# A change to a kernel

A Trainium2 kernel in Tile for eight cores. Each change is traced through the code before it is run; then its result is given, and at the end why.

## The inputs

From the reference program:

~~~python
kernel_name = 'mk_adj_preln_d2_adj_r2_f6cdd2'
_drawn_inputs = setup_float32
def setup_float32(seed: int=0):
    np.random.seed(seed)
    _w = jnp.asarray
    def _rec_inputs():
        import jax
        import jax.numpy as jnp
        _gk = jax.random.key(0)
        x = -0.000929 + 1 * jax.random.normal(jax.random.fold_in(_gk, 1), (8192, 128), jnp.float32)
        _a = jax.random.bernoulli(jax.random.fold_in(_gk, 2), 0.000976562, (8192, 8192))
        _a = jnp.logical_or(_a, jnp.eye(8192, dtype=bool))
        _af = _a.astype(jnp.float32)
        adj = _af
        return (x, adj)
    x, adj = _rec_inputs()
    def _L0_gnn_setup():
        import jax, jax.numpy as jnp
        import numpy as np
        N = 4096
        D = 128
        EPS = 1e-07
        NEG = -1000000000.0
        key = jax.random.key(0)
        kx, ka, kb = jax.random.split(key, 3)
        x = jax.random.normal(kx, (N, D), dtype=jnp.float32)
        adj = jax.random.randint(ka, (N, N), 0, 2).astype(jnp.float32)
        adj = adj.at[jnp.arange(N), jnp.arange(N)].set(1.0)
        beta = jax.random.uniform(kb, (1,), dtype=jnp.float32)
        return {'x': x, 'adj': adj, 'beta': beta}
    _L0_gnn_all = _L0_gnn_setup()
    _L0_gnn_in = {k: v for k, v in _L0_gnn_all.items() if k in ('beta',)}
    del _L0_gnn_all
    def _L1_gnn_setup():
        import jax, jax.numpy as jnp
        import numpy as np
        K = 2
        NEG = -9000000000000000.0
        N, C, CO = (3072, 128, 128)
        def _ln(x, g, b, eps=1e-05):
            m = x.mean(-1, keepdims=True)
            v = ((x - m) ** 2).mean(-1, keepdims=True)
            return (x - m) / jnp.sqrt(v + eps) * g + b
        key = jax.random.key(0)
        ks = jax.random.split(key, 6)
        x = jax.random.normal(ks[0], (N, C), jnp.float32)
        adj = (jax.random.uniform(ks[1], (N, N)) < 0.01).astype(jnp.float32)
        ff0_w = jax.random.normal(ks[2], (K, C, C), jnp.float32) / np.float32(np.sqrt(C))
        ff1_w = jax.random.normal(ks[3], (K, CO, C), jnp.float32) / np.float32(np.sqrt(C))
        attn_w = jax.random.normal(ks[4], (K, 2 * C), jnp.float32) / np.float32(np.sqrt(2 * C))
        return dict(x=x, adj=adj, ff0_w=ff0_w, ff1_w=ff1_w, attn_w=attn_w, g1=jnp.ones((C,), jnp.float32), b1=jnp.zeros((C,), jnp.float32), g2=jnp.ones((C,), jnp.float32), b2=jnp.zeros((C,), jnp.float32))
    _L1_gnn_all = _L1_gnn_setup()
    _L1_gnn_in = {k: v for k, v in _L1_gnn_all.items() if k in ('ff0_w', 'ff1_w', 'attn_w', 'g1', 'b1', 'g2', 'b2')}
    del _L1_gnn_all
    return {'x': x, 'adj': adj, 'L0_gnn_beta': _L0_gnn_in['beta'], 'L1_gnn_ff0_w': _L1_gnn_in['ff0_w'], 'L1_gnn_ff1_w': _L1_gnn_in['ff1_w'], 'L1_gnn_attn_w': _L1_gnn_in['attn_w'], 'L1_gnn_g1': _L1_gnn_in['g1'], 'L1_gnn_b1': _L1_gnn_in['b1'], 'L1_gnn_g2': _L1_gnn_in['g2'], 'L1_gnn_b2': _L1_gnn_in['b2']}
def setup_float32(seed=0):
    import zlib
    import numpy as np
    out = dict(_drawn_inputs(seed))
    spreads = {'L1_gnn_g1': (1.0, 0.2),
     'L1_gnn_b1': (0.0, 0.1),
     'L1_gnn_g2': (1.0, 0.2),
     'L1_gnn_b2': (0.0, 0.1)}
    factors = {}
    for name, (base, spread) in spreads.items():
        noise = np.random.default_rng([zlib.crc32(name.encode()), seed]).standard_normal(out[name].shape)
        drawn = base * np.exp(spread * noise) if base else spread * noise
        out[name] = jnp.asarray(drawn.astype(out[name].dtype))
    for name, factor in factors.items():
        out[name] = (out[name] * factor).astype(out[name].dtype)
    return out
def setup_inputs():
    return {k: jnp.asarray(v).astype(jnp.bfloat16) for k, v in setup_float32(0).items()}
~~~

## The kernel

This version passes the check below. Parts that the changes do not touch are left out, as marked.

~~~python
import numpy as np
import ml_dtypes
import concourse.bass as bass
import concourse.tile as tile
from concourse import mybir
from concourse.kernels.custom_comms.mesh import tile_mesh_allgather_device
BF = mybir.dt.bfloat16
F32 = mybir.dt.float32
I32 = mybir.dt.int32
A = mybir.AluOpType
AF = mybir.ActivationFunctionType
AX = mybir.AxisListType
PSUM = bass.MemoryType.PSUM
GROUPS = [list(range(8))]
N, D, T = 8192, 128, 8
W1C = 130
W2C = 132
def input_shard_spec():
    s = (("core_a", "core_b", "hbm"), None)
    return {"x": s, "adj": s}
def rsqrt(nc, pool, out, in_, add, tag):
    nc.vector.tensor_scalar(out=out, in0=in_, scalar1=add, scalar2=None, op0=A.add)
    nc.scalar.activation(out=out, in_=out, func=AF.Ln)
    nc.scalar.activation(out=out, in_=out, func=AF.Exp, scale=-0.5)
def ln_stats(nc, pool, src, tag):
    st = pool.tile([128, 6], F32, name=tag + "st")
    mv = pool.tile([128, 2], F32, name=tag + "mv")
    rs = pool.tile([128, 1], F32, name=tag + "rs")
    nc.vector.bn_stats(out=st[:], in_=src)
    nc.vector.bn_aggr(out=mv[:], in_=st[:])
    rsqrt(nc, pool, rs[:], mv[:, 1:2], 1e-5, tag)
    return mv[:, 0:1], rs[:]
class K:
    pass
def load_consts(tc, nc, pool, tp, psum, ins, k):
    w0 = tp.tile([128, 2, 128], BF, name="w0")
    w1 = tp.tile([128, 2, 128], BF, name="w1")
    nc.gpsimd.dma_start(out=w0[:], in_=ins["L1_gnn_ff0_w"][:, :, :].rearrange("k o c -> o k c"))
    nc.gpsimd.dma_start(out=w1[:], in_=ins["L1_gnn_ff1_w"][:, :, :].rearrange("k o c -> o k c"))
    raw = tp.tile([8, 128], BF, name="raw")
    nc.gpsimd.dma_start(out=raw[0:4, :], in_=ins["L1_gnn_attn_w"][:, :].rearrange("k (s c) -> (k s) c", s=2))
    for i, nm in enumerate(("g1", "b1", "g2", "b2")):
        nc.gpsimd.dma_start(out=raw[4 + i:5 + i, :], in_=ins["L1_gnn_" + nm][:].unsqueeze(0))
    pc = psum.tile([128, 512], F32, name="pc")
    nc.tensor.matmul(out=pc[:, 0:8], lhsT=raw[:, :], rhs=k.ident[0:8, 0:8], start=True, stop=True)
    col = tp.tile([128, 8], BF, name="col")
    colf = tp.tile([128, 8], F32, name="colf")
    nc.vector.tensor_copy(out=col[:], in_=pc[:, 0:8])
    nc.vector.tensor_copy(out=colf[:], in_=pc[:, 0:8])
    ones = tp.tile([128, 128], BF, name="ones")
    nc.vector.memset(ones[:], 1.0)
    k.onerow = pool.tile([1, 128], BF, name="onerow")
    nc.vector.memset(k.onerow[:], 1.0)
    bb1 = tp.tile([128, 2, 128], BF, name="bb1")
    nc.vector.tensor_scalar(out=bb1[:, 0, :], in0=ones[:], scalar1=colf[:, 5:6], scalar2=None, op0=A.mult)
    nc.vector.tensor_scalar(out=bb1[:, 1, :], in0=ones[:], scalar1=colf[:, 7:8], scalar2=None, op0=A.mult)
    k.w0g = pool.tile([128, 2, 128], BF, name="w0g")
    k.w1g = pool.tile([128, 2, 128], BF, name="w1g")
    k.c0 = pool.tile([128, 2, 128], F32, name="c0")
    k.c1 = pool.tile([128, 2, 128], F32, name="c1")
    for src, dst, cst, g, which in ((w0, k.w0g, k.c0, 4, 0), (w1, k.w1g, k.c1, 6, 1)):
        pw = psum.tile([128, 512], F32, name="pc")
        for h in range(2):
            nc.tensor.matmul(out=pw[:, 128 * h:128 * h + 128], lhsT=src[:, h, :], rhs=k.ident, start=True, stop=True)
        pw2 = pw[:, 0:256].rearrange("p (h c) -> p h c", h=2)
        wt = tp.tile([128, 2, 128], BF, name="wt%d" % which)
        nc.vector.tensor_copy(out=wt[:], in_=pw2)
        nc.vector.tensor_scalar(out=dst[:], in0=pw2, scalar1=colf[:, g:g + 1], scalar2=None, op0=A.mult)
        pb = psum.tile([128, 512], F32, name="pc")
        nc.tensor.matmul(out=pb[:, 0:256], lhsT=bb1[:, which, :], rhs=wt[:].rearrange("p h c -> p (h c)"), start=True, stop=True)
        nc.vector.tensor_copy(out=cst[:], in_=pb[:, 0:256].rearrange("p (h c) -> p h c", h=2))
    pv = psum.tile([128, 512], F32, name="pc")
    for h in range(2):
        nc.tensor.matmul(out=pv[:, 2 * h:2 * h + 2], lhsT=w0[:, h, :], rhs=col[:, 2 * h:2 * h + 2], start=True, stop=True)
    vraw = tp.tile([128, 4], BF, name="vraw")
    k.v = pool.tile([128, 4], BF, name="v")
    nc.vector.tensor_copy(out=vraw[:], in_=pv[:, 0:4])
    nc.vector.tensor_scalar(out=k.v[:], in0=pv[:, 0:4], scalar1=colf[:, 4:5], scalar2=None, op0=A.mult)
    ps = psum.tile([128, 512], F32, name="pc")
    nc.tensor.matmul(out=ps[:, 0:4], lhsT=bb1[:, 0, :], rhs=vraw[:], start=True, stop=True)
    k.vb = pool.tile([128, 4], F32, name="vb")
    nc.vector.tensor_copy(out=k.vb[:], in_=ps[:, 0:4])
    k.c1row = pool.tile([1, 2, 128], BF, name="c1row")
    nc.vector.tensor_copy(out=k.c1row[:], in_=k.c1[0:1, :, :])
def stage_a(tc, nc, pool, tp, ins, k):
    k.mine = pool.tile([128, T * W1S], BF, name="mine1")
    m3 = k.mine[:].rearrange("p (t w) -> p t w", t=T)
    st = tp.tile([128, T, 6], F32, name="ast")
    mv = tp.tile([128, T, 2], F32, name="amv")
    sq = tp.tile([128, T, 128], BF, name="asq")
    rs = tp.tile([128, T], F32, name="ars")
    uu = tp.tile([128, T], F32, name="auu")
    ri = tp.tile([128, T], F32, name="ari")
    u = tp.tile([128, T, 128], BF, name="au")
    k.n = pool.tile([128, T], F32, name="nrm")
    for t in range(T):
        nc.vector.bn_stats(out=st[:, t, :], in_=k.x[:, t, :])
    for t in range(T):
        nc.vector.bn_aggr(out=mv[:, t, :], in_=st[:, t, :])
    for t in range(T):
        nc.vector.tensor_scalar(out=u[:, t, :], in0=k.x[:, t, :], scalar1=mv[:, t, 0:1], scalar2=0.0, op0=A.subtract, op1=A.max)
    for t in range(T):
        nc.scalar.activation(out=sq[:, t, :], in_=u[:, t, :], func=AF.Square, accum_out=uu[:, t:t + 1])
    nc.vector.tensor_scalar(out=rs[:], in0=mv[:, :, 1], scalar1=1e-5, scalar2=None, op0=A.add)
    nc.vector.tensor_scalar(out=uu[:], in0=uu[:], scalar1=1e-30, scalar2=None, op0=A.max)
    nc.scalar.activation(out=rs[:], in_=rs[:], func=AF.Ln)
    nc.scalar.activation(out=uu[:], in_=uu[:], func=AF.Ln)
    nc.scalar.activation(out=ri[:], in_=uu[:], func=AF.Exp, scale=-0.5)
    nc.vector.tensor_tensor(out=rs[:], in0=uu[:], in1=rs[:], op=A.subtract)
    nc.scalar.activation(out=k.n[:], in_=rs[:], func=AF.Exp, scale=0.5)
    nc.vector.tensor_copy(out=m3[:, :, 128], in_=k.n[:])
    nc.vector.tensor_tensor(out=m3[:, :, 129], in0=k.n[:], in1=m3[:, :, 128], op=A.subtract)
    for t in range(T):
        nc.vector.tensor_scalar(out=m3[:, t, 0:128], in0=u[:, t, :], scalar1=ri[:, t:t + 1], scalar2=None, op0=A.mult)
def dense(tc, nc, ins, k, every1, own_out):
    adj = ins["adj"]
    pid = nc.partition_id()
    with tc.tile_pool(name="dp", bufs=1) as dp, tc.tile_pool(name="dq", bufs=1, space=PSUM) as dq:
        Am = dp.tile([128, N], BF, name="dA")
        h2o = dp.tile([128, T * 128], BF, name="dh2")
        x1o = dp.tile([128, T * 128], F32, name="dx1")
        sto = dp.tile([128, T * 4], F32, name="dst")
        mine2 = dp.tile([128, T * W2C], BF, name="dm2")
        e3 = every1[:].rearrange("p c (t w) -> p (c t) w", w=W1C)
        S = dp.tile([128, N], F32, name="dS")
        E = dp.tile([128, N], BF, name="dE")
        ET = dp.tile([128, 512], BF, name="dET")
        hT = dp.tile([128, N], BF, name="dhT")
        hi = dp.tile([128, 128], BF, name="dhi")
        hiT = dp.tile([128, 128], BF, name="dhiT")
        mx = dp.tile([128, 16], F32, name="dmx")
        nmx = dp.tile([128, 1], F32, name="dnmx")
        dn = dp.tile([128, 16], F32, name="ddn")
        den = dp.tile([128, 1], F32, name="dden")
        ni = dp.tile([128, 1], F32, name="dni")
        w = dp.tile([128, 512], F32, name="dw")
        am = dp.tile([128, 512], F32, name="dam")
        tmp = dp.tile([128, 128], F32, name="dtmp")
        x1 = dp.tile([128, 128], F32, name="dx")
        hb = dp.tile([128, 128], BF, name="dhb")
        xh = dp.tile([128, 128], BF, name="dxh")
        row = dp.tile([128, W2C], BF, name="drow")
        sf = dp.tile([128, 4], F32, name="dsf")
        pS = [dq.tile([128, 512], F32, name="dpS%d" % i) for i in range(2)]
        pN = dq.tile([128, 512], F32, name="dpN")
        pT = dq.tile([128, 512], F32, name="dpT")
        pV = dq.tile([128, 512], F32, name="dpV")
        pE = dq.tile([128, 512], F32, name="dpE")
        def softmax_t(dst_pv):
            for c in range(16):
                nc.vector.tensor_reduce(out=mx[:, c:c + 1], in_=S[:, 512 * c:512 * c + 512], axis=AX.X, op=A.max)
# ... lines 152 to 165 left out
        with tc.tile_pool(name="dv", bufs=1) as dv:
            V = dv.tile([128, 64, 128], BF, name="dV")
# ... lines 168 to 172 left out
            nall = dv.tile([128, 64], F32, name="dnall")
# ... lines 174 to 215 left out
        with tc.tile_pool(name="dw", bufs=1) as dw:
            every2 = dw.tile([128, 8, T * W2C], BF, name="dev2")
# ... lines 218 to 258 left out
AQ = 6
W1S = W1C
W2S = 260
WIN = 40
SR = 104
NG = 17
U16 = mybir.dt.int16
def sparse_consts(tc, nc, pool, tp, t1, ins, k):
    k.beta = pool.tile([128, 1], F32, name="beta")
    bb = tp.tile([128, 1], BF, name="betab")
    nc.sync.dma_start(out=bb[:], in_=ins["L0_gnn_beta"][:].unsqueeze(0).to_broadcast([128, 1]))
    nc.vector.tensor_copy(out=k.beta[:], in_=bb[:])
    bf = ml_dtypes.bfloat16
    i = np.arange(128)
    packed = np.zeros((128, 17), np.float32)
    packed[i, i % 16] = 2.0 ** (i // 16)
    packed[:, 16] = 1.0
    tri = (i[:, None] <= i[None, :]).astype(np.float32)
    dsc = np.diag(2.0 ** (i // 16))
    iota = np.concatenate([40 - np.arange(40), 1 + np.arange(40)])
    cat = np.concatenate([packed, tri, dsc, np.eye(128), np.broadcast_to(iota, (128, 80))], axis=1).astype(bf)
    tab = nc.inline_tensor(cat)
    k.cat = pool.tile([128, cat.shape[1]], BF, name="cat")
    nc.sync.dma_start(out=k.cat[:], in_=tab[:, :])
    k.packed = k.cat[:, 0:17]
    k.tri = k.cat[:, 17:145]
    k.dsc = k.cat[:, 145:273]
    k.ident = k.cat[:, 273:401]
    k.iota = k.cat[:, 401:481]
    bm = np.concatenate([np.broadcast_to((1 << (i // 16)).reshape(1, 128), (128, 128)), np.diag(1 << (i // 16))], axis=1).astype(np.int16)
    bt = nc.inline_tensor(bm)
    k.imask = t1.tile([128, 256], U16, name="imask")
    nc.gpsimd.dma_start(out=k.imask[:], in_=bt[:, :])
    k.bitm = k.imask[:, 0:128].rearrange("p (a b) -> p a b", a=8)
    k.eyem = k.imask[:, 128:256]
    no = np.ones((8, 8, 2, 32), np.float32)
    for c in range(8):
        for t in range(8):
            b = 8 * c + t
            no[c, t, b % 2, b // 2] = 0.0
    nt = nc.inline_tensor(no.reshape(8, 512).astype(bf))
    k.notown = t1.tile([128, T, 64], BF, name="notown")
    nc.gpsimd.dma_start(out=k.notown[:].rearrange("p t b -> p (t b)"), in_=nt[bass.ds(k.pid, 1), :].to_broadcast([128, 512]))
    k.eps = pool.tile([128, 1], F32, name="epsc")
    nc.gpsimd.memset(k.eps[:], 1e-5)
    k.nab = pool.tile([128, 1], F32, name="nab")
    nc.vector.tensor_scalar(out=k.nab[:], in0=k.beta[:], scalar1=-1.0, scalar2=None, op0=A.mult)
    nc.vector.tensor_tensor(out=k.nab[:], in0=k.nab[:], in1=k.beta[:], op=A.min)
def selcols(t, k, m, z):
    o = (32 * t + m) * SR + 64 * z
    return k.sel[:, o:o + 64]
def gather(nc, t, k, out, g, rhs):
    for z in range(2):
        for hf in range(2):
            m = 2 * g + hf
            nc.tensor.matmul(out=out[64 * hf:64 * hf + 64, :], lhsT=selcols(t, k, m, z), rhs=rhs(2 * m + z), start=z == 0, stop=z == 1, tile_position=(0, 64 * hf), skip_group_check=True)
def own_pairs(tc, nc, tp, psum, k):
    for c in range(2):
        pa = psum.tile([128, 512], F32, name="pc")
        for q in range(4):
            nc.tensor.matmul(out=pa[:, 128 * q:128 * q + 128], lhsT=k.hiT[:, 4 * c + q, :], rhs=k.hiTb[:, 4 * c + q, :], start=True, stop=True)
        nc.scalar.activation(out=k.Eown[:, 4 * c:4 * c + 4, :], in_=pa[:].rearrange("p (t i) -> p t i", t=4), func=AF.Exp)
        pd = psum.tile([128, 512], F32, name="pc")
        for q in range(4):
            nc.tensor.matmul(out=pd[:, 128 * q:128 * q + 128], lhsT=k.adg[:, 4 * c + q, :], rhs=k.dsc, start=True, stop=True)
        mo = k.M[:, 4 * c:4 * c + 4, 16, :]
        nc.vector.tensor_copy(out=mo, in_=pd[:].rearrange("p (t i) -> p t i", t=4))
        nc.vector.tensor_tensor(out=k.Eown[:, 4 * c:4 * c + 4, :], in0=k.Eown[:, 4 * c:4 * c + 4, :], in1=mo, op=A.mult)
        nc.vector.tensor_tensor(out=mo, in0=mo, in1=k.eyem.unsqueeze(1).to_broadcast([128, 4, 128]), op=A.max)
def front(tc, nc, t, k, fp, aq, pw, pf, adj):
    wsb = fp.tile([128, 64, 17], BF, name="wsb")
    for qd in range(4):
        a = []
        for e in range(2):
            a.append(aq.tile([128, 1024], BF, name="aq"))
            o = 2048 * qd + 1024 * e
            nc.sync.dma_start(out=a[e][:], in_=adj[t * 128:t * 128 + 128, o:o + 1024])
        p = pw.tile([128, 512], F32, name="pw")
        for b in range(16):
            nc.tensor.matmul(out=p[:, 17 * b:17 * b + 17], lhsT=a[b // 8][:, 128 * (b % 8):128 * (b % 8) + 128], rhs=k.packed, start=True, stop=True)
        nc.scalar.activation(out=wsb[:, 16 * qd:16 * qd + 16, :], in_=p[:, 0:272].rearrange("p (b w) -> p b w", w=17), func=AF.Copy)
    act = fp.tile([128, 2, 32], BF, name="act")
    nc.vector.scalar_tensor_tensor(out=act[:], in0=wsb[:, :, 16].rearrange("p (m z) -> p z m", z=2), scalar=0.0,
                                   in1=k.notown[:, t, :].rearrange("p (z m) -> p z m", z=2), op0=A.is_gt, op1=A.mult)
    af = act[:].rearrange("p z m -> p (z m)")
    pp = pw.tile([128, 512], F32, name="pw")
    nc.tensor.matmul(out=pp[:, 0:64], lhsT=k.tri, rhs=af, start=True, stop=True)
    posm = fp.tile([128, 64], BF, name="posm")
    nc.vector.tensor_tensor(out=posm[:], in0=pp[:, 0:64], in1=af, op=A.mult)
    nc.vector.tensor_copy(out=k.cnt[:, t, :], in_=pp[:, 0:64])
    px = k.pxp.tile([128, 64, 40], BF, name="px")
    nc.gpsimd.tensor_copy(out=px[:].rearrange("p (m z) s -> p z m s", z=2), in_=posm[:].rearrange("p (z m) -> p z m", z=2).unsqueeze(3).to_broadcast([128, 2, 32, 40]))
    sel = k.sel[:, t * 32 * SR:(t + 1) * 32 * SR].rearrange("p (m r) -> p m r", r=SR)[:, :, 24:104]
    nc.vector.tensor_tensor(out=sel, in0=px[:].rearrange("p (m z) s -> p m (z s)", z=2), in1=k.iota.unsqueeze(1).to_broadcast([128, 32, 80]), op=A.is_equal)
    pg = pf.tile([128, 512], F32, name="pf")
    for g in range(16):
        gather(nc, t, k, pg[:, 16 * g:16 * g + 16], g, lambda b: wsb[:, b, 0:16])
    gw = fp.tile([128, 16, 16], U16, name="gw")
    nc.vector.tensor_copy(out=gw[:], in_=pg[:, 0:256].rearrange("p (g w) -> p g w", w=16))
    nc.vector.tensor_tensor(out=k.M[:, t, 0:16, :].rearrange("p g (k w) -> p g k w", w=16), in0=gw[:].unsqueeze(2).to_broadcast([128, 16, 8, 16]),
                            in1=k.bitm.unsqueeze(1).to_broadcast([128, 16, 8, 16]), op=A.bitwise_and)
PIECES = ((0, 3), (3, 3), (6, 3), (9, 3), (12, 2), (14, 2))
def layer0(tc, nc, t, k, bp, pb, pm, e3):
    V = bp.tile([128, 16, W1S], BF, name="V")
    Vn = k.Vn[t % 2]
    GT = k.gtp.tile([128, 2048], BF, name="GT")
    E = bp.tile([128, 16, 128], BF, name="E")
    ns = bp.tile([128, 16], F32, name="ns")
    for g0, ng in PIECES:
        pv = pb.tile([128, 512], F32, name="pb")
# ... lines 369 to 376 left out
    for pc in range(4):
        pg = pb.tile([128, 512], F32, name="pb")
# ... lines 379 to 384 left out
    for pc in range(4):
        pS = pb.tile([128, 512], F32, name="pb")
# ... lines 387 to 393 left out
    po = pm.tile([128, 512], F32, name="po")
# ... lines 395 to 397 left out
    rd = bp.tile([128, 1], F32, name="rd")
    nc.vector.tensor_copy(out=k.den0[:, t:t + 1], in_=po[:, 128:129])
    nc.vector.reciprocal(out=rd[:], in_=po[:, 128:129])
    x1 = k.x1[:, t, :]
    nc.vector.scalar_tensor_tensor(out=x1, in0=po[:, 0:128], scalar=rd[:], in1=k.x[:, t, :], op0=A.mult, op1=A.add)
    st = bp.tile([128, 6], F32, name="st")
    mv = bp.tile([128, 2], F32, name="mv")
    mv2 = bp.tile([128, 2], F32, name="mv2")
    l1 = bp.tile([128, 4], F32, name="l1")
    u = bp.tile([128, 128], F32, name="u")
    nc.vector.bn_stats(out=st[:], in_=x1)
    nc.vector.bn_aggr(out=mv[:], in_=st[:])
    nc.scalar.activation(out=l1[:, 0:1], in_=mv[:, 1:2], func=AF.Ln, bias=k.eps[:])
    nc.vector.tensor_scalar(out=u[:], in0=x1, scalar1=mv[:, 0:1], scalar2=0.0, op0=A.subtract, op1=A.max)
    nc.vector.bn_stats(out=st[:], in_=u[:])
    nc.vector.bn_aggr(out=mv2[:], in_=st[:])
    nc.scalar.activation(out=l1[:, 2:3], in_=l1[:, 0:1], func=AF.Exp, scale=-1.0)
    nc.scalar.activation(out=l1[:, 1:2], in_=l1[:, 0:1], func=AF.Exp, scale=-0.5)
    nc.scalar.activation(out=l1[:, 3:4], in_=mv2[:, 1:2], func=AF.Ln, bias=k.eps[:], scale=l1[:, 2:3])
    nc.scalar.activation(out=l1[:, 3:4], in_=l1[:, 3:4], func=AF.Exp, scale=-0.5)
    nc.vector.tensor_tensor(out=l1[:, 3:4], in0=l1[:, 3:4], in1=l1[:, 1:2], op=A.mult)
    nc.gpsimd.tensor_scalar(out=k.h2[:, t, :], in0=u[:], scalar1=l1[:, 1:2], scalar2=None, op0=A.mult)
    row = k.mine2[:, t, :]
    xh = bp.tile([128, 128], BF, name="xh")
    nc.vector.tensor_scalar(out=xh[:], in0=u[:], scalar1=mv2[:, 0:1], scalar2=l1[:, 3:4], op0=A.subtract, op1=A.mult)
    nc.tensor.matmul(out=po[:, 129:257], lhsT=xh[:], rhs=k.ident, start=True, stop=True)
    xT = bp.tile([128, 128], BF, name="xT")
    nc.scalar.activation(out=xT[:], in_=po[:, 129:257], func=AF.Copy)
    nc.tensor.matmul(out=po[:, 257:261], lhsT=xT[:], rhs=k.v[:], start=True, stop=True)
    nc.tensor.matmul(out=po[:, 0:256], lhsT=xT[:], rhs=k.w0g[:].rearrange("p h c -> p (h c)"), start=True, stop=True)
    s4 = k.s4[:, t, :]
    nc.vector.tensor_tensor(out=s4, in0=po[:, 257:261], in1=k.vb[:], op=A.add)
    tz = s4.rearrange("p (h z) -> p z h", z=2)
    dx = bp.tile([128, 2], F32, name="dx")
    nc.scalar.activation(out=dx[:], in_=tz[:, 1, :], func=AF.Exp, scale=0.01)
    nc.scalar.activation(out=row[:, 258:260], in_=tz[:, 1, :], func=AF.Exp, scale=0.99)
    nc.scalar.activation(out=k.rcol[:, t, :], in_=tz[:, 0, :], func=AF.Exp, scale=-0.99)
    nc.scalar.activation(out=row[:, 256:258], in_=tz[:, 1, :], func=AF.Exp, scale=0.01)
    for h in range(2):
        nc.vector.tensor_scalar(out=row[:, 128 * h:128 * h + 128], in0=po[:, 128 * h:128 * h + 128], scalar1=dx[:, h:h + 1], scalar2=None, op0=A.mult)
def rows_r(tc, nc, k, t, pm):
    pr = pm.tile([128, 512], F32, name="pz")
    for h in range(2):
        nc.tensor.matmul(out=pr[:, 128 * h:128 * h + 128], lhsT=k.rcol[:, t, h:h + 1].to_broadcast([128, 128]), rhs=k.ident, start=True, stop=True)
    nc.scalar.activation(out=k.rb[:, t, :, :], in_=pr[:, 0:256].rearrange("p (h i) -> p h i", h=2), func=AF.Copy)
def layer1(tc, nc, t, k, bp, pb, pm, pzp, f3):
    V = bp.tile([128, NG, 2, 129], BF, name="V12")
    dq = bp.tile([128, NG, 4], BF, name="dq")
    nc.gpsimd.tensor_copy(out=dq[:, 16, :], in_=k.mine2[:, t, 256:260])
    pd = pm.tile([128, 512], F32, name="pd")
# ... lines 448 to 452 left out
    hc = bp.tile([128, 2, 128], BF, name="hc")
    nc.gpsimd.tensor_tensor(out=hc[:], in0=k.h2[:, t, :].unsqueeze(1).to_broadcast([128, 2, 128]), in1=k.c0[:], op=A.add)
    for pc in range(8):
        pv = pb.tile([128, 512], F32, name="pb")
# ... lines 457 to 459 left out
    W = []
    for h in range(2):
        qe = bp.tile([128, NG, 128], BF, name="qe")
        nc.gpsimd.tensor_copy(out=qe[:], in_=dq[:, :, 2 + h:3 + h].to_broadcast([128, NG, 128]))
        w = bp.tile([128, NG, 128], BF, name="W%d" % h)
# ... lines 465 to 467 left out
    att = bp.tile([128, 2, 128], F32, name="att")
    mv = bp.tile([128, 2, 2], F32, name="mv")
    rd = bp.tile([128, 2], F32, name="rd")
    st = bp.tile([128, 2, 6], F32, name="st")
    rs = bp.tile([128, 2], F32, name="rs")
    z = bp.tile([128, 2, 128], BF, name="z")
    zT = bp.tile([128, 2, 128], BF, name="zT")
    po = pm.tile([128, 512], F32, name="po")
    pz = pzp.tile([128, 512], F32, name="pz")
# ... lines 477 to 493 left out
    e = bp.tile([128, 2, 128], F32, name="e")
    y = bp.tile([128, 2, 128], F32, name="y")
    p2 = pz[:, 256:512].rearrange("p (h i) -> p h i", h=2)
    nc.scalar.activation(out=e[:], in_=p2, func=AF.Exp)
    nc.scalar.activation(out=y[:], in_=p2, func=AF.Relu)
    nc.vector.scalar_tensor_tensor(out=e[:], in0=e[:], scalar=1.0, in1=y[:], op0=A.min, op1=A.add)
    nc.gpsimd.tensor_tensor(out=y[:, 0, :], in0=e[:, 0, :], in1=e[:, 1, :], op=A.add)
    nc.vector.tensor_scalar(out=y[:, 0, :], in0=y[:, 0, :], scalar1=0.5, scalar2=-1.0, op0=A.mult, op1=A.add)
    nc.vector.tensor_tensor(out=k.send[t // 2][:, (t % 2) * 128:(t % 2) * 128 + 128], in0=y[:, 0, :], in1=k.x1[:, t, :], op=A.add)
def flags(tc, nc, k, pool):
    mx = pool.tile([128, 8], F32, name="fmx")
    f1 = pool.tile([128, 8], F32, name="ff")
    pr = pool.tile([128, T, 32], F32, name="fpair")
    ng = pool.tile([128, T * 4], F32, name="fneg")
    nc.vector.tensor_reduce(out=mx[:, 0:1], in_=k.cnt[:], axis=AX.XY, op=A.max)
    nc.vector.tensor_tensor(out=pr[:], in0=k.cnt[:, :, 0:32], in1=k.cnt[:, :, 32:64], op=A.add)
    nc.vector.tensor_reduce(out=mx[:, 1:2], in_=pr[:], axis=AX.XY, op=A.max)
    nc.vector.tensor_reduce(out=mx[:, 2:3], in_=k.s4[:], axis=AX.XY, op=A.max)
    nc.vector.tensor_scalar(out=ng[:], in0=k.s4[:].rearrange("p t w -> p (t w)"), scalar1=-1.0, scalar2=None, op0=A.mult)
    nc.vector.tensor_reduce(out=mx[:, 3:4], in_=ng[:], axis=AX.X, op=A.max)
    nc.vector.tensor_reduce(out=mx[:, 4:5], in_=k.den0[:], axis=AX.X, op=A.min)
    nc.vector.tensor_reduce(out=mx[:, 5:6], in_=k.n[:], axis=AX.X, op=A.min)
    nc.vector.tensor_copy(out=mx[:, 6:7], in_=k.nab[:])
    for c, (lim, op) in enumerate(((40.5, A.is_gt), (64.5, A.is_gt), (40.0, A.is_gt), (40.0, A.is_gt), (1e-30, A.is_lt), (0.9, A.is_lt), (-30.0, A.is_lt))):
        nc.vector.tensor_scalar(out=f1[:, c:c + 1], in0=mx[:, c:c + 1], scalar1=lim, scalar2=None, op0=op)
    nc.vector.tensor_reduce(out=k.fl[:], in_=f1[:, 0:7], axis=AX.X, op=A.max)
def kernel(tc, ins, outs):
# ... lines 521 to 524 left out
    with tc.tile_pool(name="per", bufs=1) as pool:
        k.fl = pool.tile([128, 1], F32, name="fl")
        flg = pool.tile([1, 1], I32, name="flg")
        k.send = [pool.tile([128, 258 if i == 0 else 256], BF, name="send%d" % i) for i in range(4)]
        fs = pool.tile([128, 1], BF, name="fs")
        onec = pool.tile([128, 1], BF, name="onec")
        nc.gpsimd.memset(onec[:], 1.0)
        with tc.tile_pool(name="mid", bufs=1) as mid:
            k.sel = mid.tile([128, T * 32 * SR + 24], BF, name="sel")
            k.M = mid.tile([128, T, NG, 128], U16, name="M")
            k.cnt = mid.tile([128, T, 64], BF, name="cnt")
            k.x1 = mid.tile([128, T, 128], F32, name="x1")
            k.h2 = mid.tile([128, T, 128], BF, name="h2")
            k.s4 = mid.tile([128, T, 4], F32, name="s4")
            k.den0 = mid.tile([128, T], F32, name="den0")
            k.rcol = mid.tile([128, T, 2], BF, name="rcol")
            k.mine2 = mid.tile([128, T, W2S], BF, name="mine2")
            with tc.tile_pool(name="t1", bufs=1) as t1, tc.tile_pool(name="fp", bufs=2) as fp, \
                    tc.tile_pool(name="aq", bufs=AQ) as aq, tc.tile_pool(name="pxp", bufs=1) as k.pxp, \
                    tc.tile_pool(name="pw", bufs=2, space=PSUM) as pw, tc.tile_pool(name="pf", bufs=1, space=PSUM) as pf, \
                    tc.tile_pool(name="pm", bufs=2, space=PSUM) as pm:
                k.hiT = t1.tile([128, T, 128], BF, name="hiT")
                k.Eown = t1.tile([128, T, 128], BF, name="Eown")
                k.hiTb = t1.tile([128, T, 128], BF, name="hiTb")
                k.hown = t1.tile([128, T, 129], BF, name="hown")
                k.adg = t1.tile([128, T, 128], BF, name="adg")
                every1 = t1.tile([128, 8, T * W1S], BF, name="every1")
                with tc.tile_pool(name="tp", bufs=1) as tp, tc.tile_pool(name="pp", bufs=2, space=PSUM) as psum:
                    nc.vector.memset(k.sel[:, 0:T * 32 * SR].rearrange("p (q r) -> p q r", r=SR)[:, :, 0:24], 0.0)
                    nc.vector.memset(k.sel[:, T * 32 * SR:T * 32 * SR + 24], 0.0)
                    k.Vn = [t1.tile([128, 16, 129], BF, name="Vn%d" % i) for i in range(2)]
                    for v in k.Vn:
                        nc.vector.memset(v[:, :, 128:129], 1.0)
                    k.pid = nc.partition_id()
                    k.x = pool.tile([128, T, 128], BF, name="x")
                    xr = ins["x"][:, :].rearrange("(t p) d -> p t d", p=128)
                    nc.sync.dma_start(out=k.x[:, 0:4, :], in_=xr[:, 0:4, :])
                    nc.sync.dma_start(out=k.x[:, 4:8, :], in_=xr[:, 4:8, :])
                    sparse_consts(tc, nc, pool, tp, t1, ins, k)
                    for t in range(T):
                        nc.gpsimd.dma_start(out=k.adg[:, t, :], in_=ins["adj"][t * 128:t * 128 + 128, bass.ds(k.pid * 1024 + t * 128, 128)])
                    stage_a(tc, nc, pool, tp, ins, k)
                    tile_mesh_allgather_device(tc, every1[:], k.mine[:], "R p f -> S p R f", replica_groups=GROUPS)
                    load_consts(tc, nc, pool, tp, psum, ins, k)
                    m3 = k.mine[:].rearrange("p (t w) -> p t w", t=T)
                    for c in range(2):
                        pt = psum.tile([128, 512], F32, name="pc")
                        for q in range(4):
                            nc.tensor.matmul(out=pt[:, 128 * q:128 * q + 128], lhsT=m3[:, 4 * c + q, 0:128], rhs=k.ident, start=True, stop=True)
                        p4 = pt[:].rearrange("p (t i) -> p t i", t=4)
                        nc.vector.tensor_copy(out=k.hiT[:, 4 * c:4 * c + 4, :], in_=p4)
                        nc.scalar.activation(out=k.hiTb[:, 4 * c:4 * c + 4, :], in_=p4, func=AF.Copy, scale=k.beta[:])
                    nc.gpsimd.memset(k.hown[:, :, 128:129], 1.0)
                    for t in range(T):
                        nc.scalar.activation(out=k.hown[:, t, 0:128], in_=m3[:, t, 0:128], func=AF.Copy, scale=k.n[:, t:t + 1])
                    own_pairs(tc, nc, tp, psum, k)
                e3 = every1[:].rearrange("p c (t w) -> p (c t) w", w=W1S)
                AHEAD = 3
                for t in range(AHEAD):
                    front(tc, nc, t, k, fp, aq, pw, pf, ins["adj"])
                with tc.tile_pool(name="bp", bufs=3) as bp, tc.tile_pool(name="gtp", bufs=2) as k.gtp, tc.tile_pool(name="pb", bufs=3, space=PSUM) as pb:
                    for t in range(T):
                        layer0(tc, nc, t, k, bp, pb, pm, e3)
                        if t + AHEAD < T:
                            front(tc, nc, t + AHEAD, k, fp, aq, pw, pf, ins["adj"])
            with tc.tile_pool(name="t2", bufs=1) as t2, tc.tile_pool(name="cp", bufs=2) as bp, \
                    tc.tile_pool(name="pm2", bufs=1, space=PSUM) as pm, tc.tile_pool(name="pz2", bufs=2, space=PSUM) as pzp, tc.tile_pool(name="pb2", bufs=4, space=PSUM) as pb:
                every2 = t2.tile([128, 8, T * W2S], BF, name="every2")
                k.rb = t2.tile([128, T, 2, 128], BF, name="rb")
                tile_mesh_allgather_device(tc, every2[:], k.mine2[:].rearrange("p t w -> p (t w)"), "R p f -> S p R f", replica_groups=GROUPS)
                f3 = every2[:].rearrange("p c (t w) -> p (c t) w", w=W2S)
                for t in range(T):
                    rows_r(tc, nc, k, t, pzp)
                with tc.tile_pool(name="flp", bufs=1) as flp:
                    flags(tc, nc, k, flp)
                nc.vector.tensor_copy(out=k.send[0][:, 256:257], in_=k.fl[:])
                nc.vector.memset(k.send[0][:, 257:258], 0.0)
                with tc.tile_pool(name="ev", bufs=2) as ev:
                    for t in range(T):
# ... lines 604 to 607 left out
                        every = ev.tile([128, 8, w], BF, name="every3")
# ... lines 609 to 613 left out
        with tc.tile_pool(name="pfl", bufs=1, space=PSUM) as pf:
            pfl = pf.tile([128, 512], F32, name="pfl")
# ... lines 616 to 618 left out
        with tc.If(fl > 0):
            with tc.tile_pool(name="fb", bufs=1) as fb:
                own_out = pool.tile([128, T * 128], BF, name="own_out")
                again = fb.tile([128, 8, T * W1C], BF, name="again")
                tile_mesh_allgather_device(tc, again[:], k.mine[:], "R p f -> S p R f", replica_groups=GROUPS)
                dense(tc, nc, ins, k, again, own_out)
            with tc.tile_pool(name="fo", bufs=1) as fo:
                every = fo.tile([128, 8, T * 128], BF, name="every4")
# ... lines 627 to 630 left out
~~~

## The check

Each version is built for the chip and then run in the instruction-level simulator with its race detector on. The run must end, and the outputs must be finite and agree with the reference within bounds. A version can fail by a data race, a semaphore race, a deadlock, NaN or inf, wrong values, a read of memory that it has not written, or a refusal by the build. The simulator fills memory that was never written with NaN and refuses most reads of bytes that still belong to an earlier tile. Tile gives a tile its slot at its first write; tiles of one tag take their slots in the order in which the code first writes them, while other ready work may be reordered; a deadlock over slots is found when the kernel is built. The race detector takes semaphore waits and drains, with what follows from them, as order. Queue order serves between TensorE's matmuls and transposes, except in the row-tile case below; on another engine it does not order a compute instruction's write after an earlier compute instruction's read, whatever the distance. It also counts as data races, when nothing orders them, two engines on one PSUM bank and 32-partition quadrant, reads included; two matmuls from different row tiles of one tiling mode into one bank and quadrant; and two Pool instructions in which different Q7 cores both read or both write the same 16 partitions, the cores being counted from each operand's start partition. A wait on an engine's compute instruction covers its earlier compute instructions. Most reads of SBUF or PSUM bytes last written under another tensor's name are refused, padding included.

## Change 1, to the kernel above

~~~diff
--- before.py
+++ after.py
@@ -41,7 +41,7 @@
     nc.gpsimd.dma_start(out=raw[0:4, :], in_=ins["L1_gnn_attn_w"][:, :].rearrange("k (s c) -> (k s) c", s=2))
     for i, nm in enumerate(("g1", "b1", "g2", "b2")):
         nc.gpsimd.dma_start(out=raw[4 + i:5 + i, :], in_=ins["L1_gnn_" + nm][:].unsqueeze(0))
-    pc = psum.tile([128, 512], F32, name="pc")
+    pc = psum.tile([128, 512], F32, name="po")
     nc.tensor.matmul(out=pc[:, 0:8], lhsT=raw[:, :], rhs=k.ident[0:8, 0:8], start=True, stop=True)
     col = tp.tile([128, 8], BF, name="col")
     colf = tp.tile([128, 8], F32, name="colf")
@@ -59,24 +59,31 @@
     k.c0 = pool.tile([128, 2, 128], F32, name="c0")
     k.c1 = pool.tile([128, 2, 128], F32, name="c1")
     for src, dst, cst, g, which in ((w0, k.w0g, k.c0, 4, 0), (w1, k.w1g, k.c1, 6, 1)):
-        pw = psum.tile([128, 512], F32, name="pc")
+        pw = psum.tile([128, 512], F32, name="po")
         for h in range(2):
             nc.tensor.matmul(out=pw[:, 128 * h:128 * h + 128], lhsT=src[:, h, :], rhs=k.ident, start=True, stop=True)
         pw2 = pw[:, 0:256].rearrange("p (h c) -> p h c", h=2)
         wt = tp.tile([128, 2, 128], BF, name="wt%d" % which)
         nc.vector.tensor_copy(out=wt[:], in_=pw2)
         nc.vector.tensor_scalar(out=dst[:], in0=pw2, scalar1=colf[:, g:g + 1], scalar2=None, op0=A.mult)
-        pb = psum.tile([128, 512], F32, name="pc")
+        pb = psum.tile([128, 512], F32, name="po")
         nc.tensor.matmul(out=pb[:, 0:256], lhsT=bb1[:, which, :], rhs=wt[:].rearrange("p h c -> p (h c)"), start=True, stop=True)
         nc.vector.tensor_copy(out=cst[:], in_=pb[:, 0:256].rearrange("p (h c) -> p h c", h=2))
-    pv = psum.tile([128, 512], F32, name="pc")
+    pv = psum.tile([128, 512], F32, name="po")
     for h in range(2):
         nc.tensor.matmul(out=pv[:, 2 * h:2 * h + 2], lhsT=w0[:, h, :], rhs=col[:, 2 * h:2 * h + 2], start=True, stop=True)
     vraw = tp.tile([128, 4], BF, name="vraw")
     k.v = pool.tile([128, 4], BF, name="v")
     nc.vector.tensor_copy(out=vraw[:], in_=pv[:, 0:4])
     nc.vector.tensor_scalar(out=k.v[:], in0=pv[:, 0:4], scalar1=colf[:, 4:5], scalar2=None, op0=A.mult)
-    ps = psum.tile([128, 512], F32, name="pc")
+    inv = tp.tile([128, 128], BF, name="inv")
+    nc.vector.memset(inv[:], 1.0 / 128)
+    pq = psum.tile([128, 512], F32, name="po")
+    nc.tensor.matmul(out=pq[:, 0:256], lhsT=inv[:], rhs=k.w0g[:].rearrange("p h c -> p (h c)"), start=True, stop=True)
+    nc.tensor.matmul(out=pq[:, 256:260], lhsT=inv[:], rhs=k.v[:], start=True, stop=True)
+    nc.vector.tensor_tensor(out=k.w0g[:], in0=k.w0g[:], in1=pq[:, 0:256].rearrange("p (h c) -> p h c", h=2), op=A.subtract)
+    nc.vector.tensor_tensor(out=k.v[:], in0=k.v[:], in1=pq[:, 256:260], op=A.subtract)
+    ps = psum.tile([128, 512], F32, name="po")
     nc.tensor.matmul(out=ps[:, 0:4], lhsT=bb1[:, 0, :], rhs=vraw[:], start=True, stop=True)
     k.vb = pool.tile([128, 4], F32, name="vb")
     nc.vector.tensor_copy(out=k.vb[:], in_=ps[:, 0:4])
@@ -314,11 +321,11 @@
             nc.tensor.matmul(out=out[64 * hf:64 * hf + 64, :], lhsT=selcols(t, k, m, z), rhs=rhs(2 * m + z), start=z == 0, stop=z == 1, tile_position=(0, 64 * hf), skip_group_check=True)
 def own_pairs(tc, nc, tp, psum, k):
     for c in range(2):
-        pa = psum.tile([128, 512], F32, name="pc")
+        pa = psum.tile([128, 512], F32, name="po")
         for q in range(4):
             nc.tensor.matmul(out=pa[:, 128 * q:128 * q + 128], lhsT=k.hiT[:, 4 * c + q, :], rhs=k.hiTb[:, 4 * c + q, :], start=True, stop=True)
         nc.scalar.activation(out=k.Eown[:, 4 * c:4 * c + 4, :], in_=pa[:].rearrange("p (t i) -> p t i", t=4), func=AF.Exp)
-        pd = psum.tile([128, 512], F32, name="pc")
+        pd = psum.tile([128, 512], F32, name="po")
         for q in range(4):
             nc.tensor.matmul(out=pd[:, 128 * q:128 * q + 128], lhsT=k.adg[:, 4 * c + q, :], rhs=k.dsc, start=True, stop=True)
         mo = k.M[:, 4 * c:4 * c + 4, 16, :]
@@ -337,15 +344,13 @@
         for b in range(16):
             nc.tensor.matmul(out=p[:, 17 * b:17 * b + 17], lhsT=a[b // 8][:, 128 * (b % 8):128 * (b % 8) + 128], rhs=k.packed, start=True, stop=True)
         nc.scalar.activation(out=wsb[:, 16 * qd:16 * qd + 16, :], in_=p[:, 0:272].rearrange("p (b w) -> p b w", w=17), func=AF.Copy)
-    act = fp.tile([128, 2, 32], BF, name="act")
-    nc.vector.scalar_tensor_tensor(out=act[:], in0=wsb[:, :, 16].rearrange("p (m z) -> p z m", z=2), scalar=0.0,
+    af = k.act[:, t, :]
+    nc.vector.scalar_tensor_tensor(out=af.rearrange("p (z m) -> p z m", z=2), in0=wsb[:, :, 16].rearrange("p (m z) -> p z m", z=2), scalar=0.0,
                                    in1=k.notown[:, t, :].rearrange("p (z m) -> p z m", z=2), op0=A.is_gt, op1=A.mult)
-    af = act[:].rearrange("p z m -> p (z m)")
     pp = pw.tile([128, 512], F32, name="pw")
     nc.tensor.matmul(out=pp[:, 0:64], lhsT=k.tri, rhs=af, start=True, stop=True)
     posm = fp.tile([128, 64], BF, name="posm")
     nc.vector.tensor_tensor(out=posm[:], in0=pp[:, 0:64], in1=af, op=A.mult)
-    nc.vector.tensor_copy(out=k.cnt[:, t, :], in_=pp[:, 0:64])
     px = k.pxp.tile([128, 64, 40], BF, name="px")
     nc.gpsimd.tensor_copy(out=px[:].rearrange("p (m z) s -> p z m s", z=2), in_=posm[:].rearrange("p (z m) -> p z m", z=2).unsqueeze(3).to_broadcast([128, 2, 32, 40]))
     sel = k.sel[:, t * 32 * SR:(t + 1) * 32 * SR].rearrange("p (m r) -> p m r", r=SR)[:, :, 24:104]
@@ -404,37 +409,35 @@
     mv = bp.tile([128, 2], F32, name="mv")
     mv2 = bp.tile([128, 2], F32, name="mv2")
     l1 = bp.tile([128, 4], F32, name="l1")
-    u = bp.tile([128, 128], F32, name="u")
+    u = bp.tile([128, 128], BF, name="u")
     nc.vector.bn_stats(out=st[:], in_=x1)
     nc.vector.bn_aggr(out=mv[:], in_=st[:])
+    nc.vector.tensor_scalar(out=u[:], in0=x1, scalar1=mv[:, 0:1], scalar2=0.0, op0=A.subtract, op1=A.max)
     nc.scalar.activation(out=l1[:, 0:1], in_=mv[:, 1:2], func=AF.Ln, bias=k.eps[:])
-    nc.vector.tensor_scalar(out=u[:], in0=x1, scalar1=mv[:, 0:1], scalar2=0.0, op0=A.subtract, op1=A.max)
+    nc.tensor.matmul(out=po[:, 129:257], lhsT=u[:], rhs=k.ident, start=True, stop=True)
     nc.vector.bn_stats(out=st[:], in_=u[:])
     nc.vector.bn_aggr(out=mv2[:], in_=st[:])
     nc.scalar.activation(out=l1[:, 2:3], in_=l1[:, 0:1], func=AF.Exp, scale=-1.0)
     nc.scalar.activation(out=l1[:, 1:2], in_=l1[:, 0:1], func=AF.Exp, scale=-0.5)
+    uT = bp.tile([128, 128], BF, name="uT")
+    nc.scalar.activation(out=uT[:], in_=po[:, 129:257], func=AF.Copy)
     nc.scalar.activation(out=l1[:, 3:4], in_=mv2[:, 1:2], func=AF.Ln, bias=k.eps[:], scale=l1[:, 2:3])
     nc.scalar.activation(out=l1[:, 3:4], in_=l1[:, 3:4], func=AF.Exp, scale=-0.5)
+    nc.tensor.matmul(out=po[:, 257:261], lhsT=uT[:], rhs=k.v[:], start=True, stop=True)
+    nc.tensor.matmul(out=po[:, 0:256], lhsT=uT[:], rhs=k.w0g[:].rearrange("p h c -> p (h c)"), start=True, stop=True)
     nc.vector.tensor_tensor(out=l1[:, 3:4], in0=l1[:, 3:4], in1=l1[:, 1:2], op=A.mult)
-    nc.gpsimd.tensor_scalar(out=k.h2[:, t, :], in0=u[:], scalar1=l1[:, 1:2], scalar2=None, op0=A.mult)
     row = k.mine2[:, t, :]
-    xh = bp.tile([128, 128], BF, name="xh")
-    nc.vector.tensor_scalar(out=xh[:], in0=u[:], scalar1=mv2[:, 0:1], scalar2=l1[:, 3:4], op0=A.subtract, op1=A.mult)
-    nc.tensor.matmul(out=po[:, 129:257], lhsT=xh[:], rhs=k.ident, start=True, stop=True)
-    xT = bp.tile([128, 128], BF, name="xT")
-    nc.scalar.activation(out=xT[:], in_=po[:, 129:257], func=AF.Copy)
-    nc.tensor.matmul(out=po[:, 257:261], lhsT=xT[:], rhs=k.v[:], start=True, stop=True)
-    nc.tensor.matmul(out=po[:, 0:256], lhsT=xT[:], rhs=k.w0g[:].rearrange("p h c -> p (h c)"), start=True, stop=True)
     s4 = k.s4[:, t, :]
-    nc.vector.tensor_tensor(out=s4, in0=po[:, 257:261], in1=k.vb[:], op=A.add)
+    nc.vector.scalar_tensor_tensor(out=s4, in0=po[:, 257:261], scalar=l1[:, 3:4], in1=k.vb[:], op0=A.mult, op1=A.add)
     tz = s4.rearrange("p (h z) -> p z h", z=2)
     dx = bp.tile([128, 2], F32, name="dx")
     nc.scalar.activation(out=dx[:], in_=tz[:, 1, :], func=AF.Exp, scale=0.01)
     nc.scalar.activation(out=row[:, 258:260], in_=tz[:, 1, :], func=AF.Exp, scale=0.99)
+    nc.scalar.activation(out=row[:, 256:258], in_=tz[:, 1, :], func=AF.Exp, scale=0.01)
     nc.scalar.activation(out=k.rcol[:, t, :], in_=tz[:, 0, :], func=AF.Exp, scale=-0.99)
-    nc.scalar.activation(out=row[:, 256:258], in_=tz[:, 1, :], func=AF.Exp, scale=0.01)
-    for h in range(2):
-        nc.vector.tensor_scalar(out=row[:, 128 * h:128 * h + 128], in0=po[:, 128 * h:128 * h + 128], scalar1=dx[:, h:h + 1], scalar2=None, op0=A.mult)
+    for h in range(2):
+        nc.vector.tensor_scalar(out=row[:, 128 * h:128 * h + 128], in0=po[:, 128 * h:128 * h + 128], scalar1=l1[:, 3:4], scalar2=dx[:, h:h + 1], op0=A.mult, op1=A.mult)
+    nc.gpsimd.tensor_scalar(out=k.h2[:, t, :], in0=u[:], scalar1=l1[:, 1:2], scalar2=None, op0=A.mult)
 def rows_r(tc, nc, k, t, pm):
     pr = pm.tile([128, 512], F32, name="pz")
     for h in range(2):
@@ -500,13 +503,19 @@
     nc.gpsimd.tensor_tensor(out=y[:, 0, :], in0=e[:, 0, :], in1=e[:, 1, :], op=A.add)
     nc.vector.tensor_scalar(out=y[:, 0, :], in0=y[:, 0, :], scalar1=0.5, scalar2=-1.0, op0=A.mult, op1=A.add)
     nc.vector.tensor_tensor(out=k.send[t // 2][:, (t % 2) * 128:(t % 2) * 128 + 128], in0=y[:, 0, :], in1=k.x1[:, t, :], op=A.add)
-def flags(tc, nc, k, pool):
+def flags(tc, nc, k, pool, psum):
     mx = pool.tile([128, 8], F32, name="fmx")
     f1 = pool.tile([128, 8], F32, name="ff")
     pr = pool.tile([128, T, 32], F32, name="fpair")
     ng = pool.tile([128, T * 4], F32, name="fneg")
-    nc.vector.tensor_reduce(out=mx[:, 0:1], in_=k.cnt[:], axis=AX.XY, op=A.max)
-    nc.vector.tensor_tensor(out=pr[:], in0=k.cnt[:, :, 0:32], in1=k.cnt[:, :, 32:64], op=A.add)
+    ones = pool.tile([128, 128], BF, name="fones")
+    nc.vector.memset(ones[:], 1.0)
+    pc = psum.tile([128, 512], F32, name="pz")
+    nc.tensor.matmul(out=pc[:], lhsT=ones[:], rhs=k.act[:].rearrange("p t b -> p (t b)"), start=True, stop=True)
+    cnt = pool.tile([128, T, 64], BF, name="fcnt")
+    nc.vector.tensor_copy(out=cnt[:], in_=pc[:].rearrange("p (t b) -> p t b", t=T))
+    nc.vector.tensor_reduce(out=mx[:, 0:1], in_=cnt[:], axis=AX.XY, op=A.max)
+    nc.vector.tensor_tensor(out=pr[:], in0=cnt[:, :, 0:32], in1=cnt[:, :, 32:64], op=A.add)
     nc.vector.tensor_reduce(out=mx[:, 1:2], in_=pr[:], axis=AX.XY, op=A.max)
     nc.vector.tensor_reduce(out=mx[:, 2:3], in_=k.s4[:], axis=AX.XY, op=A.max)
     nc.vector.tensor_scalar(out=ng[:], in0=k.s4[:].rearrange("p t w -> p (t w)"), scalar1=-1.0, scalar2=None, op0=A.mult)
@@ -532,7 +541,7 @@
         with tc.tile_pool(name="mid", bufs=1) as mid:
             k.sel = mid.tile([128, T * 32 * SR + 24], BF, name="sel")
             k.M = mid.tile([128, T, NG, 128], U16, name="M")
-            k.cnt = mid.tile([128, T, 64], BF, name="cnt")
+            k.act = mid.tile([128, T, 64], BF, name="act")
             k.x1 = mid.tile([128, T, 128], F32, name="x1")
             k.h2 = mid.tile([128, T, 128], BF, name="h2")
             k.s4 = mid.tile([128, T, 4], F32, name="s4")
@@ -540,7 +549,7 @@
             k.rcol = mid.tile([128, T, 2], BF, name="rcol")
             k.mine2 = mid.tile([128, T, W2S], BF, name="mine2")
             with tc.tile_pool(name="t1", bufs=1) as t1, tc.tile_pool(name="fp", bufs=2) as fp, \
-                    tc.tile_pool(name="aq", bufs=AQ) as aq, tc.tile_pool(name="pxp", bufs=1) as k.pxp, \
+                    tc.tile_pool(name="aq", bufs=AQ) as aq, tc.tile_pool(name="pxp", bufs=1) as k.pxp, tc.tile_pool(name="tp", bufs=1) as tp, \
                     tc.tile_pool(name="pw", bufs=2, space=PSUM) as pw, tc.tile_pool(name="pf", bufs=1, space=PSUM) as pf, \
                     tc.tile_pool(name="pm", bufs=2, space=PSUM) as pm:
                 k.hiT = t1.tile([128, T, 128], BF, name="hiT")
@@ -549,40 +558,41 @@
                 k.hown = t1.tile([128, T, 129], BF, name="hown")
                 k.adg = t1.tile([128, T, 128], BF, name="adg")
                 every1 = t1.tile([128, 8, T * W1S], BF, name="every1")
-                with tc.tile_pool(name="tp", bufs=1) as tp, tc.tile_pool(name="pp", bufs=2, space=PSUM) as psum:
-                    nc.vector.memset(k.sel[:, 0:T * 32 * SR].rearrange("p (q r) -> p q r", r=SR)[:, :, 0:24], 0.0)
-                    nc.vector.memset(k.sel[:, T * 32 * SR:T * 32 * SR + 24], 0.0)
-                    k.Vn = [t1.tile([128, 16, 129], BF, name="Vn%d" % i) for i in range(2)]
-                    for v in k.Vn:
-                        nc.vector.memset(v[:, :, 128:129], 1.0)
-                    k.pid = nc.partition_id()
-                    k.x = pool.tile([128, T, 128], BF, name="x")
-                    xr = ins["x"][:, :].rearrange("(t p) d -> p t d", p=128)
-                    nc.sync.dma_start(out=k.x[:, 0:4, :], in_=xr[:, 0:4, :])
-                    nc.sync.dma_start(out=k.x[:, 4:8, :], in_=xr[:, 4:8, :])
-                    sparse_consts(tc, nc, pool, tp, t1, ins, k)
-                    for t in range(T):
-                        nc.gpsimd.dma_start(out=k.adg[:, t, :], in_=ins["adj"][t * 128:t * 128 + 128, bass.ds(k.pid * 1024 + t * 128, 128)])
-                    stage_a(tc, nc, pool, tp, ins, k)
-                    tile_mesh_allgather_device(tc, every1[:], k.mine[:], "R p f -> S p R f", replica_groups=GROUPS)
-                    load_consts(tc, nc, pool, tp, psum, ins, k)
-                    m3 = k.mine[:].rearrange("p (t w) -> p t w", t=T)
-                    for c in range(2):
-                        pt = psum.tile([128, 512], F32, name="pc")
-                        for q in range(4):
-                            nc.tensor.matmul(out=pt[:, 128 * q:128 * q + 128], lhsT=m3[:, 4 * c + q, 0:128], rhs=k.ident, start=True, stop=True)
-                        p4 = pt[:].rearrange("p (t i) -> p t i", t=4)
-                        nc.vector.tensor_copy(out=k.hiT[:, 4 * c:4 * c + 4, :], in_=p4)
-                        nc.scalar.activation(out=k.hiTb[:, 4 * c:4 * c + 4, :], in_=p4, func=AF.Copy, scale=k.beta[:])
-                    nc.gpsimd.memset(k.hown[:, :, 128:129], 1.0)
-                    for t in range(T):
-                        nc.scalar.activation(out=k.hown[:, t, 0:128], in_=m3[:, t, 0:128], func=AF.Copy, scale=k.n[:, t:t + 1])
-                    own_pairs(tc, nc, tp, psum, k)
+                nc.vector.memset(k.sel[:, 0:T * 32 * SR].rearrange("p (q r) -> p q r", r=SR)[:, :, 0:24], 0.0)
+                nc.vector.memset(k.sel[:, T * 32 * SR:T * 32 * SR + 24], 0.0)
+                k.Vn = [t1.tile([128, 16, 129], BF, name="Vn%d" % i) for i in range(2)]
+                for v in k.Vn:
+                    nc.vector.memset(v[:, :, 128:129], 1.0)
+                k.pid = nc.partition_id()
+                k.x = pool.tile([128, T, 128], BF, name="x")
+                xr = ins["x"][:, :].rearrange("(t p) d -> p t d", p=128)
+                nc.sync.dma_start(out=k.x[:, 0:4, :], in_=xr[:, 0:4, :])
+                nc.sync.dma_start(out=k.x[:, 4:8, :], in_=xr[:, 4:8, :])
+                sparse_consts(tc, nc, pool, tp, t1, ins, k)
+                for t in range(T):
+                    nc.gpsimd.dma_start(out=k.adg[:, t, :], in_=ins["adj"][t * 128:t * 128 + 128, bass.ds(k.pid * 1024 + t * 128, 128)])
+                stage_a(tc, nc, pool, tp, ins, k)
+                tile_mesh_allgather_device(tc, every1[:], k.mine[:], "R p f -> S p R f", replica_groups=GROUPS)
+                m3 = k.mine[:].rearrange("p (t w) -> p t w", t=T)
+                for c in range(2):
+                    pt = pm.tile([128, 512], F32, name="po")
+                    for q in range(4):
+                        nc.tensor.matmul(out=pt[:, 128 * q:128 * q + 128], lhsT=m3[:, 4 * c + q, 0:128], rhs=k.ident, start=True, stop=True)
+                    p4 = pt[:].rearrange("p (t i) -> p t i", t=4)
+                    nc.vector.tensor_copy(out=k.hiT[:, 4 * c:4 * c + 4, :], in_=p4)
+                    nc.scalar.activation(out=k.hiTb[:, 4 * c:4 * c + 4, :], in_=p4, func=AF.Copy, scale=k.beta[:])
+                front(tc, nc, 0, k, fp, aq, pw, pf, ins["adj"])
+                own_pairs(tc, nc, tp, pm, k)
+                nc.gpsimd.memset(k.hown[:, :, 128:129], 1.0)
+                for t in range(T):
+                    nc.scalar.activation(out=k.hown[:, t, 0:128], in_=m3[:, t, 0:128], func=AF.Copy, scale=k.n[:, t:t + 1])
+                front(tc, nc, 1, k, fp, aq, pw, pf, ins["adj"])
+                load_consts(tc, nc, pool, tp, pm, ins, k)
                 e3 = every1[:].rearrange("p c (t w) -> p (c t) w", w=W1S)
                 AHEAD = 3
-                for t in range(AHEAD):
+                for t in range(2, AHEAD):
                     front(tc, nc, t, k, fp, aq, pw, pf, ins["adj"])
-                with tc.tile_pool(name="bp", bufs=3) as bp, tc.tile_pool(name="gtp", bufs=2) as k.gtp, tc.tile_pool(name="pb", bufs=3, space=PSUM) as pb:
+                with tc.tile_pool(name="bp", bufs=2) as bp, tc.tile_pool(name="gtp", bufs=2) as k.gtp, tc.tile_pool(name="pb", bufs=3, space=PSUM) as pb:
                     for t in range(T):
                         layer0(tc, nc, t, k, bp, pb, pm, e3)
                         if t + AHEAD < T:
@@ -596,7 +606,7 @@
                 for t in range(T):
                     rows_r(tc, nc, k, t, pzp)
                 with tc.tile_pool(name="flp", bufs=1) as flp:
-                    flags(tc, nc, k, flp)
+                    flags(tc, nc, k, flp, pzp)
                 nc.vector.tensor_copy(out=k.send[0][:, 256:257], in_=k.fl[:])
                 nc.vector.memset(k.send[0][:, 257:258], 0.0)
                 with tc.tile_pool(name="ev", bufs=2) as ev:
~~~

### Trace

1. The diff in order.
 - load_consts: every PSUM tile is renamed from tag "pc" to "po". New `inv` tile in tp and `pq` in PSUM; `k.w0g` and `k.v` are centred in place.
 - own_pairs: `pa` and `pd` get tag "po".
 - front: `act` from fp becomes a slice of `k.act`; the copy into `k.cnt` goes.
 - layer0: `u` becomes BF, and `u` is transposed instead of `xh`. `uT` replaces `xT`, the scale `l1[:, 3:4]` moves behind the matmuls, and the `h2` write moves to the end.
 - flags: takes a PSUM pool; the counts come from a ones matmul into tag "pz", then `fcnt`.
 - kernel: `k.cnt` becomes `k.act` in mid. tp is opened beside pxp, and pool pp is gone. front(0) and front(1) sit between the setup blocks, load_consts follows them, bp goes from 3 to 2, and flags gets pzp.

2. PSUM banks. In the first phase, pw holds 2, pf 1 and pm 2, which is 5; pb with 3 makes 8. The removed pp held 2 and lived only before pb opened. In the second phase pm2 has tags "pd" and "po" (2), pz2 has 2 and pb2 has 4, which is 8. The new tile in flags is named "pz", so it shares the two existing slots. Eight banks of 2 KiB are what the Trainium skill gives, so both phases fit.

3. Slots of tag "po" (2). First writes come in this order: pt, pt, pa, pd, pa, pd, then pc, pw, pb, pw, pb, pv, pq, ps, then `po` of layer0 t=0.
 - Trip one: pt0 takes slot 0 and pt1 slot 1. pa (c=0) needs pt0's two readers, `k.hiT` and `k.hiTb`, which wait on PE and `k.beta`.
 - Middle: the first `pw` waits on own_pairs' last `pd`, whose reader writes `mo`. `pb` needs `wt`, read from `pw`; both tiles may live at once.
 - Last: `ps` reuses the slot of `pv`, whose readers are `vraw` and `k.v`.
 Does any holder need a later tile to be released? None does: each tile's readers depend on earlier tiles or on SBUF. front uses only pw, pf, fp, aq and pxp, and none of its operands come from load_consts. No cycle over these slots.

4. The centring algebra. `w0g` has input channel c on partitions, since src `[o, h, c]` against `k.ident` gives `[c, o]`. `inv` is 1/128, exact in bf16, so `pq[m, n]` is the mean over c for every m. With S the column sum of gW, u@(gW − mean) = u@gW − (128·mean_u)·(S/128) = (u − mean_u)@gW. The old `xh` was (u − mv2 mean)·l1[3], so a later factor l1[3] gives the same product.
 The bias terms `k.vb` and `k.c0` come from `vraw` and `wt`, neither of which is centred, so they stay right. The mean of u is of the order of its spread, so cancellation in bf16 is mild.

5. Legality of the new operands in load_consts. `k.w0g` minus `pq[:, 0:256]` has one PSUM input, within the one the Trainium skill's PSUM page allows a VectorE instruction, and a bf16 SBUF output. The two matmuls into `pq` both use start=True in one bank. Could the second start spoil the first group? It clears bits and leaves data, and the first group is already complete. The in-place subtract waits on both matmul reads through `pq`.

6. layer0, bank of `po`. Writes are hidden up to `po[:, 0:129]`. `den0`, `rd` and `x1` read it on VectorE, and `u` derives from `x1`. Then `matmul(out=po[:, 129:257], lhsT=u[:]...)` runs, so those reads come first. ScalarE reads 129:257 into `uT`; the next two matmuls need `uT`, so the overwrite by `po[:, 0:256]` of 129:256 follows that read. VectorE's s4 read of 257:261 against the PE write of 0:256 is two engines on one bank; Tile serialises same-bank pairs of two engines within a tensor. No collision is left.

7. layer0, values. `lhsT=u` with the identity gives u transposed, and `uT` as lhsT gives `[i, n]`. `s4` = po·l1[3] + vb, with one PSUM input. Row: po·l1[3]·dx, with two F32 pointer scalars of one dtype, as required. l1[3] is multiplied on VectorE before s4 in code, a tracked dependency. `mv2` now comes from the rounded u, consistent with what the matmul sees. `h2` reads u (BF) and l1[:, 1:2], all SBUF, legal on Pool. The extra rounding of u is about 2^-9, no larger than the rounding `xh` had.

8. front and `k.act`. `k.act[:, t, :]` is `[128, 64]` in order (z m). The old tile was `[2, 32]` flattened the same way, so `posm` and pp are as before. All eight slices, t=0, t=3, t=7, are written before flags reads them, and the tile lives in mid.

9. flags. `ones` `[128, 128]` against `k.act` `[128, 512]` gives column totals in one bank, 512 fp32. The former `cnt` was a prefix sum whose maximum over partitions is that total. Counts are at most 128, exact in bf16. The 40.5 and 64.5 tests see the same maxima, now on every partition. Index `cnt[:, :, 0:32] + cnt[:, :, 32:64]` adds z=0 and z=1 as before.

10. SBUF, where tp now stays beside bp, as the passing peak is near the limit.
 - tp: 512·5 for w0, w1, bb1, wt0, wt1; 256·3 for raw, ones, inv; small tiles 128; stage_a 4448, so about 7,904 bytes.
 - bp: one buffer was about 9,536 printed bytes, three were 28,608. Now it is about 9,024, two are 18,048, so 10,560 are saved. fp saves 256.
 - `k.act` equals `k.cnt`. The net is about −2,900 bytes against the passing peak.
 - flp grows from about 1,216 to about 2,496 bytes. It closes before ev, which needs 2·4,128 at the same nesting depth, so that phase's peak is unchanged.

11. bp with two buffers. Each printed tag gets one tile per trip, so trip t in effect waits for the release of trip t−2, whose accessors are all earlier code. Lines 369 to 397 are partly left out, so a tag with several tiles inside a trip cannot be seen.

12. Moved reads. `k.w0g`, `k.v`, `k.vb` and the c tiles are first read in layer0 or later, after load_consts in code. In own_pairs, `k.adg`, `k.dsc` and `k.eyem` are written by DMAs issued earlier. front(0) needs `k.packed`, `k.tri`, `k.notown`, `k.bitm` and the zeroed strips of `k.sel`, all set before it. dense may read the centred `k.w0g`, but its lines are left out; a row of zero mean gives the same product.

13. Weighing. No race, bank conflict, unwritten read or changed value follows from the printed lines. The riskiest access is the new transpose write into `po[:, 129:257]` beside VectorE reads of the same bank; `u` deriving from `x1`, with the bank tracking, closes it. Remaining doubt lies in the hidden part of layer0 under bufs=2 and in the tolerance for bf16 `u`. The forecast is a pass.

Verdict before the run: it passes the check (chance of passing: 87 in 100).

### Result

The version passed the check.

## Why change 1 passed

A near version was refused by the build:

~~~text
ValueError: Not enough space for pool "gtp" with 8 kb per partition, max_allocated=0 in MemoryType.SB. There was 4.9375 kb per partition left
Pool allocated at kernel.py:655
~~~

From that version to this one:

~~~diff
--- before.py
+++ after.py
@@ -593,5 +593,5 @@
                 for t in range(2, AHEAD):
                     front(tc, nc, t, k, fp, aq, pw, pf, ins["adj"])
-                with tc.tile_pool(name="bp", bufs=3) as bp, tc.tile_pool(name="gtp", bufs=2) as k.gtp, tc.tile_pool(name="pb", bufs=3, space=PSUM) as pb:
+                with tc.tile_pool(name="bp", bufs=2) as bp, tc.tile_pool(name="gtp", bufs=2) as k.gtp, tc.tile_pool(name="pb", bufs=3, space=PSUM) as pb:
                     for t in range(T):
                         layer0(tc, nc, t, k, bp, pb, pm, e3)
~~~

The deciding place is SBUF while layer0 runs. tp used to be opened in a `with` that closed before bp and gtp opened. Now `tc.tile_pool(name="tp", bufs=1) as tp` stands in the outer `with`, and `load_consts(tc, nc, pool, tp, pm, ins, k)` uses it after two fronts. That `with` closes only after layer0, so the roughly 7,904 bytes of tp remain held there.

`tc.tile_pool(name="bp", bufs=2)` pays for that. The near version differs in this line alone, with `bufs=3`, and the build refused it. gtp needs 8 KiB (two GT tiles of 2048 bf16), and 4.9375 KiB was left, 3,136 bytes too few. One bp buffer, by its printed tiles padded to 32 bytes, is 9,024 bytes: V 4,160, E 4,096, ns 64, `u` and `uT` 256 each, six small tiles 32 each. Dropping it leaves 5,056 + 9,024 − 8,192 = 5,888 bytes, likely, as part of layer0 is not printed.

Two buffers cost overlap, not correctness: Tile makes trip t wait for trip t−2's releases, and no slot cycle was found at build.

The deciding rule, that pools open together must fit the partition, comes from the message. The reordered transpose into `po[:, 129:257]` also holds: `u` derives from `x1`, and Tile serialises two engines on one bank within a tensor.

On a chip. No chip run of this version is shown, and a pass in the simulator leaves that open.

The trace in hindsight. The forecast was right. No step that the forecast rests on is false. Step 12's "first read in layer0 or later" holds only outside load_consts, which itself reads `k.w0g` and `k.v` for the centring and `k.c1` for `k.c1row`; Tile tracks those reads. Step 10 decided it: 7,904 bytes more for tp against 10,560 + 256 saved gives −2,912, its "about −2,900". The message agrees. With three bp buffers of 9,024 bytes the near version would use 6,112 bytes more than the passing kernel and fell 3,136 short, which puts the passing kernel 2,976 bytes under the limit while layer0 runs. Step 10 did not total the limit itself. Steps 6 and 11 leaned on left-out lines of layer0 and said so; step 12 did the same for dense. The pass settles the doubts over bp with two buffers and over bf16 `u` within the check's bounds; dense reading the centred `k.w0g` is not run as far as the print shows.

To carry over. When a change keeps a setup pool open beside a later multi-buffered pool, add up that pool's bytes against what the reduced buffer count gives back, since each buffer of the later pool may be larger than the whole pool kept open.
